# A change to a kernel

A Trainium2 kernel in Tile for eight cores. Each change is traced through the code before it is run; then its result is given, and at the end why.

## The inputs

From the reference program:

~~~python
kernel_name = 'mk_adj_preln_d2_adj_r2_54a78e'
~~~

The reference program's inputs, by name, type and shape, before any split over the cores:

~~~text
x: bfloat16 [8, 1024, 256]
adj: bfloat16 [8, 1024, 1024]
L0_gnn_W: bfloat16 [256, 512]
L1_gnn_W1: bfloat16 [512, 256]
L1_gnn_b1: bfloat16 [512]
L1_gnn_gamma: bfloat16 [512]
L1_gnn_beta: bfloat16 [512]
L1_gnn_W2: bfloat16 [256, 512]
L1_gnn_b2: bfloat16 [256]
~~~

## The kernel

This version passes the check below.

~~~python
from contextlib import ExitStack
from concourse import mybir, bass
from concourse.masks import make_identity
from concourse.libnrt import ArmIdentity
from concourse.kernels.custom_comms.operand import get_peer_info
ACT = mybir.ActivationFunctionType
ALU = mybir.AluOpType
dt = mybir.dt
BF, F32 = dt.bfloat16, dt.float32
ET = mybir.EngineType
NT, J4 = 8, 4
TINY = 1.1754944e-38
EPS = 1e-5
def input_shard_spec():
    b = ("core_a", "core_b", "hbm")
    return {"x": (b, None, None), "adj": (b, None, None)}
def _to_rank0(arm):
    base = arm.logical - arm.logical % 8
    for k in range(128):
        a = ArmIdentity(k, n=128)
        if a.logical == base:
            return get_peer_info(arm.pa, a.pa)
    raise AssertionError("rank 0 not found")
def kernel(tc, ins, outs):
    nc = tc.nc
    v, sc, gp, te = nc.vector, nc.scalar, nc.gpsimd, nc.tensor
    out = outs[0]
    x_d, adj_d = ins["x"], ins["adj"]
    with ExitStack() as es:
        sb = es.enter_context(tc.sbuf_pool(name="sb", bufs=1))
        sm = es.enter_context(tc.sbuf_pool(name="sm", bufs=4))
        sj = es.enter_context(tc.sbuf_pool(name="sj", bufs=1))
        psA = es.enter_context(tc.psum_pool(name="psA", bufs=4))
        psG = es.enter_context(tc.psum_pool(name="psG", bufs=1))
        def T(shape, d, name):
            return sb.tile([128] + list(shape), d, name=name)
        warm = T([2], F32, "warm")
        v.memset(warm[:], 1.0)
        eps_t = T([1], F32, "eps_t")
        v.memset(eps_t[:], EPS)
        sc.activation(warm[:, 1:2], warm[:, 0:1], ACT.Sqrt)
        ident = T([128], F32, "ident")
        make_identity(nc, ident[:])
        x_sb = [T([2, 256], BF, f"xin{J}") for J in range(4)]
        xv = x_d[0].rearrange("(J p b) f -> J p b f", p=128, b=2)
        for J in range(4):
            nc.sync.dma_start(out=x_sb[J][:], in_=xv[J])
        W0 = T([2, 512], BF, "W0")
        nc.sync.dma_start(out=W0[:], in_=ins["L0_gnn_W"].rearrange("(ob p) k -> p ob k", p=128))
        adj = [T([2, 1024], BF, f"adj{J}") for J in range(4)]
        av = adj_d[0].rearrange("(J p b) e -> J p b e", p=128, b=2)
        for J in range(4):
            nc.sync.dma_start(out=adj[J][:], in_=av[J])
        W1 = T([2, 2, 256], BF, "W1")
        nc.sync.dma_start(out=W1[:], in_=ins["L1_gnn_W1"].rearrange("(hb p b) o -> p hb b o", p=128, b=2))
        W2 = T([2, 512], BF, "W2")
        nc.sync.dma_start(out=W2[:], in_=ins["L1_gnn_W2"].rearrange("(ob p) k -> p ob k", p=128))
        b1b = T([2, 2], BF, "b1b")
        gam = T([512], BF, "gam")
        bet = T([512], BF, "bet")
        b2b = T([256], BF, "b2b")
        gp.dma_start(out=gam[:], in_=ins["L1_gnn_gamma"][:].partition_broadcast(128))
        gp.dma_start(out=bet[:], in_=ins["L1_gnn_beta"][:].partition_broadcast(128))
        gp.dma_start(out=b2b[:], in_=ins["L1_gnn_b2"][:].partition_broadcast(128))
        gp.dma_start(out=b1b[:], in_=ins["L1_gnn_b1"].rearrange("(hb p b) -> p hb b", p=128, b=2))
        b1f = T([4], F32, "b1f")
        gp.tensor_copy(b1f[:], b1b[:].rearrange("p a b -> p (a b)"))
        ones = T([1], BF, "ones")
        gp.memset(ones[:], 1.0)
        def ptile():
            return psA.tile([128, 512], F32, name="w")
        def transpose_pairs(dst_ps, src_bf):
            te.transpose(dst_ps, src_bf.bitcast(F32), ident[:])
        def xt(t):
            return x_sb[t // 2][:, t % 2, :]
        mv1 = T([NT, 2], F32, "mv1")
        rs1 = T([NT], F32, "rs1")
        nm1 = T([NT], F32, "nm1")
        h1 = T([NT, 256], BF, "h1")
        hT = T([NT, 128, 2], BF, "hT")
        def ln_stats(src, mv):
            st = sm.tile([128, 6], F32, name="st")
            v.bn_stats(st[:], src)
            v.bn_aggr(mv, st[:])
        def ln_finish(mv, rs, nm, n):
            sd = sm.tile([128, n], F32, name="sd")
            sc.activation(sd[:], mv[:, :, 1], ACT.Sqrt, bias=eps_t[:, 0:1])
            v.reciprocal(rs, sd[:])
            v.scalar_tensor_tensor(nm, mv[:, :, 0], -1.0, rs, op0=ALU.mult, op1=ALU.mult)
        for J in range(4):
            for b in range(2):
                t = 2 * J + b
                ln_stats(xt(t), mv1[:, t, :])
            s = slice(2 * J, 2 * J + 2)
            ln_finish(mv1[:, s, :], rs1[:, s], nm1[:, s], 2)
            for b in range(2):
                t = 2 * J + b
                sc.activation(h1[:, t, :], xt(t), ACT.Relu, bias=nm1[:, t:t + 1], scale=rs1[:, t:t + 1])
        WT = T([2, 256, 2], BF, "WT")
        pw = ptile()
        for kb in range(2):
            for ob in range(2):
                transpose_pairs(pw[:, (kb * 2 + ob) * 128:(kb * 2 + ob + 1) * 128], W0[:, ob, kb * 256:(kb + 1) * 256])
        v.tensor_copy(WT[:].rearrange("p k o b -> p (k o b)").bitcast(F32), pw[:])
        z = T([NT, 257], BF, "z")
        gp.memset(z[:, :, 256:257], 1.0)
        u = T([NT, 256], F32, "u")
        for g4 in range(2):
            ph = ptile()
            for k in range(4):
                transpose_pairs(ph[:, k * 128:(k + 1) * 128], h1[:, g4 * 4 + k, :])
            v.tensor_copy(hT[:, g4 * 4:g4 * 4 + 4].rearrange("p t n b -> p (t n b)").bitcast(F32), ph[:])
        for t in range(NT):
            puz = ptile()
            for b in range(2):
                te.matmul(puz[:], lhsT=hT[:, t, :, b], rhs=WT[:, :, :, b].rearrange("p k o -> p (k o)"),
                          start=b == 0, stop=b == 1)
            sc.copy(u[:, t, :], puz[:, 0:256])
            v.tensor_copy(z[:, t, 0:256], puz[:, 256:512])
        adjT = [T([4, 128, 2], BF, f"adjT{t}") for t in range(NT)]
        H = [T([4, 128, 2], BF, f"H{t}") for t in range(NT)]
        HT = [T([4, 128, 2], BF, f"HT{t}") for t in range(NT)]
        for t in range(NT):
            pa = ptile()
            for Jp in range(4):
                transpose_pairs(pa[:, Jp * 128:(Jp + 1) * 128], adj[t // 2][:, t % 2, Jp * 256:(Jp + 1) * 256])
            dst = adjT[t][:].rearrange("p j i b -> p (j i b)").bitcast(F32)
            if t % 2:
                v.tensor_copy(dst, pa[:])
            else:
                sc.copy(dst, pa[:])
            v.tensor_scalar(H[t][:].rearrange("p j i b -> p (j i b)"), adj[t // 2][:, t % 2, :], 0.0, None,
                            op0=ALU.not_equal)
        x1 = T([NT, 256], F32, "x1")
        base = u
        h2 = T([NT, 256], BF, "h2")
        mv2 = T([NT, 2], F32, "mv2")
        rs2 = T([NT], F32, "rs2")
        nm2 = T([NT], F32, "nm2")
        rdeg = T([NT], F32, "rdeg")
        cnt = psA.tile([128, 512], F32, name="w")
        G = [psG.tile([128, 2, 256], F32, name=f"g{k}") for k in range(4)]
        def acc_mm(Gs, e, rhs, c, first, last):
            te.matmul(Gs[e // 2][:, e % 2, :], lhsT=H[c][:, e // 2, :, e % 2], rhs=rhs,
                      start=first and e % 2 == 0, stop=last, skip_group_check=True)
        for t in range(NT):
            pg = ptile()
            for tp in range(NT):
                te.matmul(pg[:, 0:257], lhsT=adjT[t][:, tp // 2, :, tp % 2], rhs=z[:, tp, :],
                          start=tp == 0, stop=tp == NT - 1)
            v.tensor_scalar(rdeg[:, t:t + 1], pg[:, 256:257], 1e-6, None, op0=ALU.max)
            v.reciprocal(rdeg[:, t:t + 1], rdeg[:, t:t + 1])
            tmp = sm.tile([128, 256], F32, name="tmp")
            v.scalar_tensor_tensor(tmp[:], pg[:, 0:256], rdeg[:, t:t + 1], u[:, t, :], op0=ALU.mult, op1=ALU.add)
            v.scalar_tensor_tensor(x1[:, t, :], tmp[:], 0.0, xt(t), op0=ALU.max, op1=ALU.add)
            ln_stats(x1[:, t, :], mv2[:, t, :])
            ln_finish(mv2[:, t:t + 1, :], rs2[:, t:t + 1], nm2[:, t:t + 1], 1)
            sc.activation(h2[:, t, :], x1[:, t, :], ACT.Relu, bias=nm2[:, t:t + 1], scale=rs2[:, t:t + 1])
            gp.tensor_tensor(base[:, t, :], x1[:, t, :], b2b[:], op=ALU.add)
            gp.tensor_tensor(base[:, t, :], base[:, t, :], h2[:, t, :], op=ALU.add)
        CG = 4
        for c in range(CG):
            for e in range(NT):
                acc_mm(G, e, h2[:, c, :], c, c == 0, False)
        for e in range(NT):
            for c in range(CG, NT):
                acc_mm(G, e, h2[:, c, :], c, False, c == NT - 1)
        for e in range(NT):
            for c in range(NT):
                te.matmul(cnt[:, e:e + 1], lhsT=H[c][:, e // 2, :, e % 2], rhs=ones[:],
                          start=c == 0 and e == 0, stop=c == NT - 1, skip_group_check=True)
        Be = T([NT], F32, "Be")
        v.tensor_scalar(Be[:], cnt[:, 0:NT], 1.0, None, op0=ALU.max)
        v.reciprocal(Be[:], Be[:])
        for t in range(NT):
            v.tensor_scalar(HT[t][:].rearrange("p j i b -> p (j i b)"),
                            adjT[t][:].rearrange("p j i b -> p (j i b)"), 0.0, None, op0=ALU.not_equal)
        m = T([NT, 257], BF, "m")
        gp.tensor_copy(m[:, :, 256:257].rearrange("p (j b) o -> p j (b o)", b=2), adjT[0][:, :, 0, :])
        def evac_edges(Gs, dst, w):
            for e in range(NT):
                if e % 2:
                    v.tensor_scalar(dst[:, e, 0:256], Gs[e // 2][:, e % 2, :], Be[:, e:e + 1], None, op0=ALU.mult)
                else:
                    sc.activation(dst[:, e, 0:256], Gs[e // 2][:, e % 2, :], ACT.Copy, scale=Be[:, e:e + 1])
        evac_edges(G, m, 257)
        W1T = T([4, 128, 2], BF, "W1T")
        pw1 = ptile()
        for hb in range(2):
            for b in range(2):
                k = hb * 2 + b
                transpose_pairs(pw1[:, k * 128:(k + 1) * 128], W1[:, hb, b, :])
        v.tensor_copy(W1T[:].rearrange("p k i b -> p (k i b)").bitcast(F32), pw1[:])
        gW = T([2, 512], F32, "gW")
        gWc = T([2, 512], BF, "gWc")
        S = T([2], F32, "S")
        tcol = T([2], F32, "tcol")
        for ob in range(2):
            junk = sj.tile([128, 512], F32, name="tmp2")
            v.scalar_tensor_tensor(gW[:, ob, :], W2[:, ob, :], 1.0, gam[:], op0=ALU.mult, op1=ALU.mult,
                                   accum_out=S[:, ob:ob + 1])
            v.scalar_tensor_tensor(junk[:], W2[:, ob, :], 1.0, bet[:], op0=ALU.mult, op1=ALU.mult,
                                   accum_out=tcol[:, ob:ob + 1])
        v.tensor_scalar(S[:], S[:], 1.0 / 512, None, op0=ALU.mult)
        for ob in range(2):
            v.tensor_scalar(gWc[:, ob, :], gW[:, ob, :], S[:, ob:ob + 1], None, op0=ALU.subtract)
        W2T = T([2, 257, 2], BF, "W2T")
        gp.memset(W2T[:, :, 256, :], 1.0 / 512)
        pw2 = ptile()
        for hb in range(2):
            for ob in range(2):
                k = hb * 2 + ob
                transpose_pairs(pw2[:, k * 128:(k + 1) * 128], gWc[:, ob, hb * 256:(hb + 1) * 256])
        v.tensor_copy(W2T[:, :, 0:256, :].rearrange("p h o b -> p h (o b)").bitcast(F32),
                      pw2[:].rearrange("p (h o) -> p h o", h=2))
        t_bc = T([256], F32, "t_bc")
        pt = ptile()
        for ob in range(2):
            te.matmul(pt[:, ob * 128:(ob + 1) * 128], lhsT=tcol[:, ob:ob + 1].to_broadcast([128, 128]), rhs=ident[:],
                      start=ob == 0, stop=ob == 1, skip_group_check=True)
        v.tensor_copy(t_bc[:], pt[:, 0:256])
        Dn = T([NT], F32, "Dn")
        q = h1
        qT = hT
        r = T([4, 1024], BF, "r")
        r2 = T([4, 1024], BF, "r2")
        for t in range(NT):
            pq = ptile()
            for e in range(NT):
                te.matmul(pq[:, 0:257], lhsT=HT[t][:, e // 2, :, e % 2], rhs=m[:, e, :],
                          start=e == 0, stop=e == NT - 1)
            pos = sm.tile([128, 1], F32, name="pos")
            rec = sm.tile([128, 1], F32, name="rec")
            v.tensor_scalar(rec[:], pq[:, 256:257], TINY, None, op0=ALU.max)
            v.tensor_scalar(pos[:], pq[:, 256:257], 0.0, None, op0=ALU.is_gt)
            v.reciprocal(rec[:], rec[:])
            v.tensor_tensor(Dn[:, t:t + 1], rec[:], pos[:], op=ALU.mult)
            sc.activation(q[:, t, :], pq[:, 0:256], ACT.Copy, scale=Dn[:, t:t + 1])
        for g4 in range(2):
            pT = ptile()
            for k in range(4):
                transpose_pairs(pT[:, k * 128:(k + 1) * 128], q[:, g4 * 4 + k, :])
            v.tensor_copy(qT[:, g4 * 4:g4 * 4 + 4].rearrange("p t n b -> p (t n b)").bitcast(F32), pT[:])
            cs = slice(g4 * 512, g4 * 512 + 512)
            for k in range(4):
                py = ptile()
                for b in range(2):
                    te.matmul(py[:], lhsT=W1T[:, k, :, b],
                              rhs=qT[:, g4 * 4:g4 * 4 + 4, :, b].rearrange("p t n -> p (t n)"),
                              start=b == 0, stop=b == 1)
                sc.activation(r[:, k, cs], py[:], ACT.Relu, bias=b1f[:, k:k + 1])
                v.tensor_tensor(r2[:, k, cs], r[:, k, cs], r[:, k, cs], op=ALU.mult)
        xw2 = T([NT, 256], BF, "xw2")
        for t in range(NT):
            px = ptile()
            ts = slice(t * 128, t * 128 + 128)
            for k in range(4):
                te.matmul(px[:, 0:257], lhsT=r[:, k, ts], rhs=W2T[:, k // 2, :, k % 2], start=k == 0, stop=k == 3,
                          skip_group_check=True)
            for k in range(4):
                te.matmul(px[:, 257:258], lhsT=r2[:, k, ts], rhs=ones[:], start=False, stop=k == 3,
                          skip_group_check=True)
            mean = sm.tile([128, 4], F32, name="mean")
            v.tensor_copy(mean[:, 0:2], px[:, 256:258])
            v.tensor_tensor(mean[:, 2:3], mean[:, 0:1], mean[:, 0:1], op=ALU.mult)
            v.scalar_tensor_tensor(mean[:, 3:4], mean[:, 1:2], 1.0 / 512, mean[:, 2:3], op0=ALU.mult,
                                   op1=ALU.subtract)
            v.tensor_scalar(mean[:, 3:4], mean[:, 3:4], 0.0, None, op0=ALU.max)
            sd = sm.tile([128, 1], F32, name="sd3")
            sc.activation(sd[:], mean[:, 3:4], ACT.Sqrt, bias=eps_t[:, 0:1])
            v.reciprocal(sd[:], sd[:])
            v.scalar_tensor_tensor(xw2[:, t, :], px[:, 0:256], sd[:], t_bc[:], op0=ALU.mult, op1=ALU.add)
        G2 = [psG.tile([128, 2, 256], F32, name=f"g{k}") for k in range(4)]
        for c in range(CG):
            for e in range(NT):
                acc_mm(G2, e, xw2[:, c, :], c, c == 0, False)
        for e in range(NT):
            for c in range(CG, NT):
                acc_mm(G2, e, xw2[:, c, :], c, False, c == NT - 1)
        m2 = T([NT, 256], BF, "m2")
        evac_edges(G2, m2, 256)
        o_sb = [T([2, 256], BF, f"o{J}") for J in range(4)]
        recv = [T([8, 2, 256], BF, f"recv{J}") for J in range(4)]
        for t in range(NT):
            po = ptile()
            for e in range(NT):
                te.matmul(po[:, 0:256], lhsT=HT[t][:, e // 2, :, e % 2], rhs=m2[:, e, :],
                          start=e == 0, stop=e == NT - 1)
            v.scalar_tensor_tensor(o_sb[t // 2][:, t % 2, :], po[:, 0:256], Dn[:, t:t + 1], base[:, t, :],
                                   op0=ALU.mult, op1=ALU.add)
        ov = out.rearrange("r (J p b) f -> J p r b f", p=128, b=2)
        with tc.collective(replica_groups=[list(range(8))], shared_outs=[a[:] for a in recv], sems=4) as cc:
            for arm in tc.SwitchCoreId([ET.Pool], n=128):
                rank = arm.logical % 8
                if rank:
                    peer = _to_rank0(arm)
                    for J in range(4):
                        cc.remote_dma(recv[J][:, rank], o_sb[J][:], remote_sem=cc.sems[J],
                                      pid=peer.peer_pid, routing_id=peer.peer_routing_id,
                                      dma_engine_mask=peer.peer_dma_mask)
                else:
                    cc.wait_entry_barrier(synchronizes=[recv[0][:]])
                    total = 0
                    for k in range(128):
                        a = ArmIdentity(k, n=128)
                        if a.logical // 8 == arm.logical // 8 and a.logical != arm.logical:
                            total += bin(get_peer_info(a.pa, arm.pa).peer_dma_mask).count("1")
                    for J in range(4):
                        cc.wait_inc(cc.sems[J], total, acquire=[recv[J][:]])
            pid = nc.sync.partition_id()
            with tc.If(pid == 0):
                for J in range(4):
                    nc.sync.dma_start(out=ov[J][:, 0], in_=o_sb[J][:])
                    nc.sync.dma_start(out=ov[J][:, 1:8], in_=recv[J][:, 1:8])
~~~

## The check

Each version is built for the chip and then run in the instruction-level simulator with its race detector on. The run must end, and the outputs must be finite and agree with the reference within bounds. A version can fail by a data race, a semaphore race, a deadlock, NaN or inf, wrong values, a read of memory that it has not written, or a refusal by the build. The simulator fills memory that was never written with NaN and refuses most reads of bytes that still belong to an earlier tile. Tile gives a tile its slot at its first write; tiles of one tag take their slots in the order in which the code first writes them, while other ready work may be reordered; a deadlock over slots is found when the kernel is built.

## Change 1, to the kernel above

~~~diff
--- before.py
+++ after.py
@@ -23,61 +23,75 @@
     raise AssertionError("rank 0 not found")
 def kernel(tc, ins, outs):
     nc = tc.nc
+    with tc.manual_schedule(engines={ET.PE}):
+        _compute(tc, nc, ins, outs)
+def _compute(tc, nc, ins, outs):
     v, sc, gp, te = nc.vector, nc.scalar, nc.gpsimd, nc.tensor
     out = outs[0]
-    x_d, adj_d = ins["x"], ins["adj"]
     with ExitStack() as es:
         sb = es.enter_context(tc.sbuf_pool(name="sb", bufs=1))
         sm = es.enter_context(tc.sbuf_pool(name="sm", bufs=4))
-        sj = es.enter_context(tc.sbuf_pool(name="sj", bufs=1))
         psA = es.enter_context(tc.psum_pool(name="psA", bufs=4))
         psG = es.enter_context(tc.psum_pool(name="psG", bufs=1))
         def T(shape, d, name):
             return sb.tile([128] + list(shape), d, name=name)
-        warm = T([2], F32, "warm")
-        v.memset(warm[:], 1.0)
+        def ptile():
+            return psA.tile([128, 512], F32, name="w")
+        def gtile(k):
+            return psG.tile([128, 2, 256], F32, name=f"g{k}")
+        wrm = T([256], BF, "wrm")
+        v.memset(wrm[:], 1.0)
         eps_t = T([1], F32, "eps_t")
         v.memset(eps_t[:], EPS)
-        sc.activation(warm[:, 1:2], warm[:, 0:1], ACT.Sqrt)
+        act_w = T([1], F32, "act_w")
+        sc.activation(act_w[:], eps_t[:], ACT.Sqrt)
         ident = T([128], F32, "ident")
         make_identity(nc, ident[:])
         x_sb = [T([2, 256], BF, f"xin{J}") for J in range(4)]
-        xv = x_d[0].rearrange("(J p b) f -> J p b f", p=128, b=2)
+        xv = ins["x"][0].rearrange("(J p b) f -> J p b f", p=128, b=2)
         for J in range(4):
             nc.sync.dma_start(out=x_sb[J][:], in_=xv[J])
         W0 = T([2, 512], BF, "W0")
         nc.sync.dma_start(out=W0[:], in_=ins["L0_gnn_W"].rearrange("(ob p) k -> p ob k", p=128))
         adj = [T([2, 1024], BF, f"adj{J}") for J in range(4)]
-        av = adj_d[0].rearrange("(J p b) e -> J p b e", p=128, b=2)
+        av = ins["adj"][0].rearrange("(J p b) e -> J p b e", p=128, b=2)
         for J in range(4):
             nc.sync.dma_start(out=adj[J][:], in_=av[J])
         W1 = T([2, 2, 256], BF, "W1")
         nc.sync.dma_start(out=W1[:], in_=ins["L1_gnn_W1"].rearrange("(hb p b) o -> p hb b o", p=128, b=2))
         W2 = T([2, 512], BF, "W2")
         nc.sync.dma_start(out=W2[:], in_=ins["L1_gnn_W2"].rearrange("(ob p) k -> p ob k", p=128))
-        b1b = T([2, 2], BF, "b1b")
-        gam = T([512], BF, "gam")
-        bet = T([512], BF, "bet")
         b2b = T([256], BF, "b2b")
-        gp.dma_start(out=gam[:], in_=ins["L1_gnn_gamma"][:].partition_broadcast(128))
-        gp.dma_start(out=bet[:], in_=ins["L1_gnn_beta"][:].partition_broadcast(128))
-        gp.dma_start(out=b2b[:], in_=ins["L1_gnn_b2"][:].partition_broadcast(128))
-        gp.dma_start(out=b1b[:], in_=ins["L1_gnn_b1"].rearrange("(hb p b) -> p hb b", p=128, b=2))
-        b1f = T([4], F32, "b1f")
-        gp.tensor_copy(b1f[:], b1b[:].rearrange("p a b -> p (a b)"))
+        nc.sync.dma_start(out=b2b[:], in_=ins["L1_gnn_b2"][:].partition_broadcast(128))
+        par = T([3, 2, 2], BF, "par")
+        for k, nm in enumerate(("L1_gnn_b1", "L1_gnn_gamma", "L1_gnn_beta")):
+            nc.sync.dma_start(out=par[:, k], in_=ins[nm].rearrange("(hb p b) -> p hb b", p=128, b=2))
+        parf = T([3, 4], F32, "parf")
+        gp.tensor_copy(parf[:].rearrange("p k h -> p (k h)"), par[:].rearrange("p k h b -> p (k h b)"))
+        gmS = T([4], BF, "gmS")
+        gp.tensor_scalar(gmS[:], parf[:, 1, :], 1.0 / 512, None, op0=ALU.mult)
         ones = T([1], BF, "ones")
         gp.memset(ones[:], 1.0)
-        def ptile():
-            return psA.tile([128, 512], F32, name="w")
-        def transpose_pairs(dst_ps, src_bf):
+        pwarm = ptile()
+        for k in range(14):
+            te.matmul(pwarm[:, 0:256], lhsT=wrm[:, 0:128], rhs=wrm[:], start=True, stop=True)
+        def tr(dst_ps, src_bf):
             te.transpose(dst_ps, src_bf.bitcast(F32), ident[:])
         def xt(t):
             return x_sb[t // 2][:, t % 2, :]
+        def adjrow(t):
+            return adj[t // 2][:, t % 2, :]
         mv1 = T([NT, 2], F32, "mv1")
         rs1 = T([NT], F32, "rs1")
         nm1 = T([NT], F32, "nm1")
         h1 = T([NT, 256], BF, "h1")
         hT = T([NT, 128, 2], BF, "hT")
+        WT = T([2, 256, 2], BF, "WT")
+        uz = T([NT, 513], BF, "uz")
+        gp.memset(uz[:, :, 512:513], 1.0)
+        adjT = [T([4, 128, 2], BF, f"adjT{t}") for t in range(NT)]
+        H = [T([4, 128, 2], BF, f"H{t}") for t in range(NT)]
+        HT = T([NT, 4, 128, 2], BF, "HT")
         def ln_stats(src, mv):
             st = sm.tile([128, 6], F32, name="st")
             v.bn_stats(st[:], src)
@@ -87,160 +101,187 @@
             sc.activation(sd[:], mv[:, :, 1], ACT.Sqrt, bias=eps_t[:, 0:1])
             v.reciprocal(rs, sd[:])
             v.scalar_tensor_tensor(nm, mv[:, :, 0], -1.0, rs, op0=ALU.mult, op1=ALU.mult)
-        for J in range(4):
-            for b in range(2):
-                t = 2 * J + b
+        def ln1(J):
+            for t in (2 * J, 2 * J + 1):
                 ln_stats(xt(t), mv1[:, t, :])
             s = slice(2 * J, 2 * J + 2)
             ln_finish(mv1[:, s, :], rs1[:, s], nm1[:, s], 2)
+            for t in (2 * J, 2 * J + 1):
+                sc.activation(h1[:, t, :], xt(t), ACT.Relu, bias=nm1[:, t:t + 1], scale=rs1[:, t:t + 1])
+        def h1T(J):
+            ph = ptile()
+            for k in range(2):
+                tr(ph[:, k * 128:(k + 1) * 128], h1[:, J * 2 + k, :])
+            v.tensor_copy(hT[:, J * 2:J * 2 + 2].rearrange("p t n b -> p (t n b)").bitcast(F32), ph[:, 0:256])
+        def uzmm(t):
+            pu = ptile()
             for b in range(2):
-                t = 2 * J + b
-                sc.activation(h1[:, t, :], xt(t), ACT.Relu, bias=nm1[:, t:t + 1], scale=rs1[:, t:t + 1])
-        WT = T([2, 256, 2], BF, "WT")
+                te.matmul(pu[:], lhsT=hT[:, t, :, b], rhs=WT[:, :, :, b].rearrange("p k o -> p (k o)"),
+                          start=b == 0, stop=b == 1)
+            if t % 3 == 2:
+                v.tensor_copy(uz[:, t, 0:512], pu[:])
+            else:
+                sc.copy(uz[:, t, 0:512], pu[:])
+        def adj_T(t):
+            pa = gtile(t % 4)[:].rearrange("p a b -> p (a b)")
+            for Jp in range(4):
+                tr(pa[:, Jp * 128:(Jp + 1) * 128], adjrow(t)[:, Jp * 256:(Jp + 1) * 256])
+            dst = adjT[t][:].rearrange("p j i b -> p (j i b)").bitcast(F32)
+            if t % 2:
+                v.tensor_copy(dst, pa)
+            else:
+                sc.copy(dst, pa)
+        def mkH(t):
+            v.tensor_scalar(H[t][:].rearrange("p j i b -> p (j i b)"), adjrow(t), 0.0, None, op0=ALU.not_equal)
+        def mkHT(t):
+            v.tensor_scalar(HT[:, t].rearrange("p j i b -> p (j i b)"),
+                            adjT[t][:].rearrange("p j i b -> p (j i b)"), 0.0, None, op0=ALU.not_equal)
+        for J in range(4):
+            ln1(J)
         pw = ptile()
         for kb in range(2):
             for ob in range(2):
-                transpose_pairs(pw[:, (kb * 2 + ob) * 128:(kb * 2 + ob + 1) * 128], W0[:, ob, kb * 256:(kb + 1) * 256])
-        v.tensor_copy(WT[:].rearrange("p k o b -> p (k o b)").bitcast(F32), pw[:])
-        z = T([NT, 257], BF, "z")
-        gp.memset(z[:, :, 256:257], 1.0)
-        u = T([NT, 256], F32, "u")
-        for g4 in range(2):
-            ph = ptile()
-            for k in range(4):
-                transpose_pairs(ph[:, k * 128:(k + 1) * 128], h1[:, g4 * 4 + k, :])
-            v.tensor_copy(hT[:, g4 * 4:g4 * 4 + 4].rearrange("p t n b -> p (t n b)").bitcast(F32), ph[:])
-        for t in range(NT):
-            puz = ptile()
-            for b in range(2):
-                te.matmul(puz[:], lhsT=hT[:, t, :, b], rhs=WT[:, :, :, b].rearrange("p k o -> p (k o)"),
-                          start=b == 0, stop=b == 1)
-            sc.copy(u[:, t, :], puz[:, 0:256])
-            v.tensor_copy(z[:, t, 0:256], puz[:, 256:512])
-        adjT = [T([4, 128, 2], BF, f"adjT{t}") for t in range(NT)]
-        H = [T([4, 128, 2], BF, f"H{t}") for t in range(NT)]
-        HT = [T([4, 128, 2], BF, f"HT{t}") for t in range(NT)]
-        for t in range(NT):
-            pa = ptile()
-            for Jp in range(4):
-                transpose_pairs(pa[:, Jp * 128:(Jp + 1) * 128], adj[t // 2][:, t % 2, Jp * 256:(Jp + 1) * 256])
-            dst = adjT[t][:].rearrange("p j i b -> p (j i b)").bitcast(F32)
-            if t % 2:
-                v.tensor_copy(dst, pa[:])
-            else:
-                sc.copy(dst, pa[:])
-            v.tensor_scalar(H[t][:].rearrange("p j i b -> p (j i b)"), adj[t // 2][:, t % 2, :], 0.0, None,
-                            op0=ALU.not_equal)
+                k = kb * 2 + ob
+                tr(pw[:, k * 128:(k + 1) * 128], W0[:, ob, kb * 256:(kb + 1) * 256])
+        sc.copy(WT[:].rearrange("p k o b -> p (k o b)").bitcast(F32), pw[:])
+        h1T(0)
+        h1T(1)
+        for t in range(4):
+            uzmm(t)
+        h1T(2)
+        adj_T(0)
+        h1T(3)
+        adj_T(1)
+        for t in range(4, 8):
+            uzmm(t)
+        adj_T(2)
+        adj_T(3)
         x1 = T([NT, 256], F32, "x1")
-        base = u
+        base = T([NT, 256], F32, "base")
         h2 = T([NT, 256], BF, "h2")
         mv2 = T([NT, 2], F32, "mv2")
         rs2 = T([NT], F32, "rs2")
         nm2 = T([NT], F32, "nm2")
-        rdeg = T([NT], F32, "rdeg")
-        cnt = psA.tile([128, 512], F32, name="w")
-        G = [psG.tile([128, 2, 256], F32, name=f"g{k}") for k in range(4)]
-        def acc_mm(Gs, e, rhs, c, first, last):
-            te.matmul(Gs[e // 2][:, e % 2, :], lhsT=H[c][:, e // 2, :, e % 2], rhs=rhs,
-                      start=first and e % 2 == 0, stop=last, skip_group_check=True)
-        for t in range(NT):
+        deg = T([NT], F32, "deg")
+        def agg(t):
             pg = ptile()
             for tp in range(NT):
-                te.matmul(pg[:, 0:257], lhsT=adjT[t][:, tp // 2, :, tp % 2], rhs=z[:, tp, :],
+                te.matmul(pg[:, 0:257], lhsT=adjT[t][:, tp // 2, :, tp % 2], rhs=uz[:, tp, 256:513],
                           start=tp == 0, stop=tp == NT - 1)
-            v.tensor_scalar(rdeg[:, t:t + 1], pg[:, 256:257], 1e-6, None, op0=ALU.max)
-            v.reciprocal(rdeg[:, t:t + 1], rdeg[:, t:t + 1])
+            v.tensor_scalar(deg[:, t:t + 1], pg[:, 256:257], 1e-6, None, op0=ALU.max)
+            v.reciprocal(deg[:, t:t + 1], deg[:, t:t + 1])
             tmp = sm.tile([128, 256], F32, name="tmp")
-            v.scalar_tensor_tensor(tmp[:], pg[:, 0:256], rdeg[:, t:t + 1], u[:, t, :], op0=ALU.mult, op1=ALU.add)
+            v.scalar_tensor_tensor(tmp[:], pg[:, 0:256], deg[:, t:t + 1], uz[:, t, 0:256], op0=ALU.mult,
+                                   op1=ALU.add)
             v.scalar_tensor_tensor(x1[:, t, :], tmp[:], 0.0, xt(t), op0=ALU.max, op1=ALU.add)
             ln_stats(x1[:, t, :], mv2[:, t, :])
             ln_finish(mv2[:, t:t + 1, :], rs2[:, t:t + 1], nm2[:, t:t + 1], 1)
             sc.activation(h2[:, t, :], x1[:, t, :], ACT.Relu, bias=nm2[:, t:t + 1], scale=rs2[:, t:t + 1])
             gp.tensor_tensor(base[:, t, :], x1[:, t, :], b2b[:], op=ALU.add)
             gp.tensor_tensor(base[:, t, :], base[:, t, :], h2[:, t, :], op=ALU.add)
-        CG = 4
-        for c in range(CG):
+        def acc_mm(Gs, e, rhs, c, first, last):
+            te.matmul(Gs[e // 2][:, e % 2, :], lhsT=H[c][:, e // 2, :, e % 2], rhs=rhs,
+                      start=first and e % 2 == 0, stop=last, skip_group_check=True)
+        def gc(Gs, src, c):
             for e in range(NT):
-                acc_mm(G, e, h2[:, c, :], c, c == 0, False)
+                acc_mm(Gs, e, src[:, c, :], c, c == 0, False)
+        def ge(Gs, src, cs, after=None):
+            for e in range(NT):
+                for c in cs:
+                    acc_mm(Gs, e, src[:, c, :], c, False, c == cs[-1])
+                if after:
+                    after(e)
+        for t in range(4):
+            mkH(t)
+        agg(0)
+        adj_T(4)
+        agg(1)
+        adj_T(5)
+        mkH(4)
+        mkH(5)
+        agg(2)
+        adj_T(6)
+        agg(3)
+        adj_T(7)
+        mkH(6)
+        mkH(7)
+        G = [gtile(k) for k in range(4)]
+        junk = T([NT, 128], BF, "junk")
+        cnt = T([NT], F32, "cnt")
+        gc(G, h2, 0)
+        for t in range(4, 8):
+            agg(t)
+            if t < 7:
+                gc(G, h2, t - 3)
+            mkHT(2 * t - 8)
+            mkHT(2 * t - 7)
         for e in range(NT):
-            for c in range(CG, NT):
-                acc_mm(G, e, h2[:, c, :], c, False, c == NT - 1)
-        for e in range(NT):
-            for c in range(NT):
-                te.matmul(cnt[:, e:e + 1], lhsT=H[c][:, e // 2, :, e % 2], rhs=ones[:],
-                          start=c == 0 and e == 0, stop=c == NT - 1, skip_group_check=True)
+            sc.activation(junk[:], HT[:, :, e // 2, :, e % 2], ACT.Copy, accum_out=cnt[:, e:e + 1])
         Be = T([NT], F32, "Be")
-        v.tensor_scalar(Be[:], cnt[:, 0:NT], 1.0, None, op0=ALU.max)
+        v.tensor_scalar(Be[:], cnt[:], 1.0, None, op0=ALU.max)
         v.reciprocal(Be[:], Be[:])
-        for t in range(NT):
-            v.tensor_scalar(HT[t][:].rearrange("p j i b -> p (j i b)"),
-                            adjT[t][:].rearrange("p j i b -> p (j i b)"), 0.0, None, op0=ALU.not_equal)
         m = T([NT, 257], BF, "m")
         gp.tensor_copy(m[:, :, 256:257].rearrange("p (j b) o -> p j (b o)", b=2), adjT[0][:, :, 0, :])
-        def evac_edges(Gs, dst, w):
-            for e in range(NT):
+        def edge_evac(Gs, dst):
+            def f(e):
+                src = Gs[e // 2][:, e % 2, :]
                 if e % 2:
-                    v.tensor_scalar(dst[:, e, 0:256], Gs[e // 2][:, e % 2, :], Be[:, e:e + 1], None, op0=ALU.mult)
+                    v.tensor_scalar(dst[:, e, 0:256], src, Be[:, e:e + 1], None, op0=ALU.mult)
                 else:
-                    sc.activation(dst[:, e, 0:256], Gs[e // 2][:, e % 2, :], ACT.Copy, scale=Be[:, e:e + 1])
-        evac_edges(G, m, 257)
+                    sc.activation(dst[:, e, 0:256], src, ACT.Copy, scale=Be[:, e:e + 1])
+            return f
+        gc(G, h2, 4)
+        gc(G, h2, 5)
+        ge(G, h2, (6, 7), edge_evac(G, m))
         W1T = T([4, 128, 2], BF, "W1T")
         pw1 = ptile()
-        for hb in range(2):
-            for b in range(2):
-                k = hb * 2 + b
-                transpose_pairs(pw1[:, k * 128:(k + 1) * 128], W1[:, hb, b, :])
+        for k in range(4):
+            tr(pw1[:, k * 128:(k + 1) * 128], W1[:, k // 2, k % 2, :])
         v.tensor_copy(W1T[:].rearrange("p k i b -> p (k i b)").bitcast(F32), pw1[:])
-        gW = T([2, 512], F32, "gW")
-        gWc = T([2, 512], BF, "gWc")
-        S = T([2], F32, "S")
-        tcol = T([2], F32, "tcol")
-        for ob in range(2):
-            junk = sj.tile([128, 512], F32, name="tmp2")
-            v.scalar_tensor_tensor(gW[:, ob, :], W2[:, ob, :], 1.0, gam[:], op0=ALU.mult, op1=ALU.mult,
-                                   accum_out=S[:, ob:ob + 1])
-            v.scalar_tensor_tensor(junk[:], W2[:, ob, :], 1.0, bet[:], op0=ALU.mult, op1=ALU.mult,
-                                   accum_out=tcol[:, ob:ob + 1])
-        v.tensor_scalar(S[:], S[:], 1.0 / 512, None, op0=ALU.mult)
-        for ob in range(2):
-            v.tensor_scalar(gWc[:, ob, :], gW[:, ob, :], S[:, ob:ob + 1], None, op0=ALU.subtract)
-        W2T = T([2, 257, 2], BF, "W2T")
-        gp.memset(W2T[:, :, 256, :], 1.0 / 512)
+        W2T = T([2, 256, 2], BF, "W2T")
+        gWT = T([2, 256, 2], BF, "gWT")
         pw2 = ptile()
         for hb in range(2):
             for ob in range(2):
                 k = hb * 2 + ob
-                transpose_pairs(pw2[:, k * 128:(k + 1) * 128], gWc[:, ob, hb * 256:(hb + 1) * 256])
-        v.tensor_copy(W2T[:, :, 0:256, :].rearrange("p h o b -> p h (o b)").bitcast(F32),
-                      pw2[:].rearrange("p (h o) -> p h o", h=2))
+                tr(pw2[:, k * 128:(k + 1) * 128], W2[:, ob, hb * 256:(hb + 1) * 256])
+        sc.copy(W2T[:].rearrange("p h o b -> p (h o b)").bitcast(F32), pw2[:])
+        def w2prep():
+            pst = ptile()
+            S_bc = T([256], F32, "S_bc")
+            for j in range(2):
+                for k in range(4):
+                    col = gmS[:, k:k + 1] if j == 0 else par[:, 2, k // 2, k % 2:k % 2 + 1]
+                    te.matmul(pst[:, j * 256:(j + 1) * 256], lhsT=col.to_broadcast([128, 128]),
+                              rhs=W2T[:, k // 2, :, k % 2], start=j == 0 and k == 0, stop=k == 3,
+                              skip_group_check=True)
+            sc.copy(S_bc[:], pst[:, 0:256])
+            sc.copy(t_bc[:], pst[:, 256:512])
+            for k in range(4):
+                v.scalar_tensor_tensor(gWT[:, k // 2, :, k % 2], W2T[:, k // 2, :, k % 2], parf[:, 1, k:k + 1],
+                                       S_bc[:], op0=ALU.mult, op1=ALU.subtract)
         t_bc = T([256], F32, "t_bc")
-        pt = ptile()
-        for ob in range(2):
-            te.matmul(pt[:, ob * 128:(ob + 1) * 128], lhsT=tcol[:, ob:ob + 1].to_broadcast([128, 128]), rhs=ident[:],
-                      start=ob == 0, stop=ob == 1, skip_group_check=True)
-        v.tensor_copy(t_bc[:], pt[:, 0:256])
         Dn = T([NT], F32, "Dn")
-        q = h1
-        qT = hT
+        q = T([NT, 256], BF, "q")
+        qT = T([NT, 128, 2], BF, "qT")
         r = T([4, 1024], BF, "r")
         r2 = T([4, 1024], BF, "r2")
-        for t in range(NT):
+        def qmm(t):
             pq = ptile()
             for e in range(NT):
-                te.matmul(pq[:, 0:257], lhsT=HT[t][:, e // 2, :, e % 2], rhs=m[:, e, :],
+                te.matmul(pq[:, 0:257], lhsT=HT[:, t, e // 2, :, e % 2], rhs=m[:, e, :],
                           start=e == 0, stop=e == NT - 1)
-            pos = sm.tile([128, 1], F32, name="pos")
             rec = sm.tile([128, 1], F32, name="rec")
             v.tensor_scalar(rec[:], pq[:, 256:257], TINY, None, op0=ALU.max)
-            v.tensor_scalar(pos[:], pq[:, 256:257], 0.0, None, op0=ALU.is_gt)
             v.reciprocal(rec[:], rec[:])
-            v.tensor_tensor(Dn[:, t:t + 1], rec[:], pos[:], op=ALU.mult)
+            v.tensor_scalar(Dn[:, t:t + 1], pq[:, 256:257], 0.0, rec[:], op0=ALU.is_gt, op1=ALU.mult)
             sc.activation(q[:, t, :], pq[:, 0:256], ACT.Copy, scale=Dn[:, t:t + 1])
-        for g4 in range(2):
+        def q_T(g4):
             pT = ptile()
             for k in range(4):
-                transpose_pairs(pT[:, k * 128:(k + 1) * 128], q[:, g4 * 4 + k, :])
+                tr(pT[:, k * 128:(k + 1) * 128], q[:, g4 * 4 + k, :])
             v.tensor_copy(qT[:, g4 * 4:g4 * 4 + 4].rearrange("p t n b -> p (t n b)").bitcast(F32), pT[:])
+        def y1(g4):
             cs = slice(g4 * 512, g4 * 512 + 512)
             for k in range(4):
                 py = ptile()
@@ -248,67 +289,103 @@
                     te.matmul(py[:], lhsT=W1T[:, k, :, b],
                               rhs=qT[:, g4 * 4:g4 * 4 + 4, :, b].rearrange("p t n -> p (t n)"),
                               start=b == 0, stop=b == 1)
-                sc.activation(r[:, k, cs], py[:], ACT.Relu, bias=b1f[:, k:k + 1])
+                if k % 2:
+                    v.tensor_scalar(r[:, k, cs], py[:], parf[:, 0, k:k + 1], 0.0, op0=ALU.add, op1=ALU.max)
+                else:
+                    sc.activation(r[:, k, cs], py[:], ACT.Relu, bias=parf[:, 0, k:k + 1])
                 v.tensor_tensor(r2[:, k, cs], r[:, k, cs], r[:, k, cs], op=ALU.mult)
+        rs3 = T([NT], F32, "rs3")
+        def stats(g4):
+            pst = ptile()
+            for k in range(4):
+                for j in range(2):
+                    for i in range(4):
+                        t = g4 * 4 + i
+                        src = (r, r2)[j]
+                        te.matmul(pst[:, j * 4 + i:j * 4 + i + 1], lhsT=src[:, k, t * 128:t * 128 + 128],
+                                  rhs=ones[:], start=k == 0 and j == 0 and i == 0, stop=k == 3,
+                                  skip_group_check=True)
+            mom = sm.tile([128, 2, 4], F32, name="mom")
+            var = sm.tile([128, 4], F32, name="var")
+            v.tensor_scalar(mom[:], pst[:, 0:8].rearrange("p (j i) -> p j i", j=2), 1.0 / 512, None, op0=ALU.mult)
+            v.tensor_tensor(var[:], mom[:, 0, :], mom[:, 0, :], op=ALU.mult)
+            v.tensor_tensor(var[:], mom[:, 1, :], var[:], op=ALU.subtract)
+            v.tensor_scalar(var[:], var[:], 0.0, None, op0=ALU.max)
+            sc.activation(var[:], var[:], ACT.Sqrt, bias=eps_t[:, 0:1])
+            v.reciprocal(rs3[:, g4 * 4:g4 * 4 + 4], var[:])
         xw2 = T([NT, 256], BF, "xw2")
-        for t in range(NT):
+        def xw2mm(t):
             px = ptile()
-            ts = slice(t * 128, t * 128 + 128)
-            for k in range(4):
-                te.matmul(px[:, 0:257], lhsT=r[:, k, ts], rhs=W2T[:, k // 2, :, k % 2], start=k == 0, stop=k == 3,
-                          skip_group_check=True)
-            for k in range(4):
-                te.matmul(px[:, 257:258], lhsT=r2[:, k, ts], rhs=ones[:], start=False, stop=k == 3,
-                          skip_group_check=True)
-            mean = sm.tile([128, 4], F32, name="mean")
-            v.tensor_copy(mean[:, 0:2], px[:, 256:258])
-            v.tensor_tensor(mean[:, 2:3], mean[:, 0:1], mean[:, 0:1], op=ALU.mult)
-            v.scalar_tensor_tensor(mean[:, 3:4], mean[:, 1:2], 1.0 / 512, mean[:, 2:3], op0=ALU.mult,
-                                   op1=ALU.subtract)
-            v.tensor_scalar(mean[:, 3:4], mean[:, 3:4], 0.0, None, op0=ALU.max)
-            sd = sm.tile([128, 1], F32, name="sd3")
-            sc.activation(sd[:], mean[:, 3:4], ACT.Sqrt, bias=eps_t[:, 0:1])
-            v.reciprocal(sd[:], sd[:])
-            v.scalar_tensor_tensor(xw2[:, t, :], px[:, 0:256], sd[:], t_bc[:], op0=ALU.mult, op1=ALU.add)
-        G2 = [psG.tile([128, 2, 256], F32, name=f"g{k}") for k in range(4)]
-        for c in range(CG):
-            for e in range(NT):
-                acc_mm(G2, e, xw2[:, c, :], c, c == 0, False)
-        for e in range(NT):
-            for c in range(CG, NT):
-                acc_mm(G2, e, xw2[:, c, :], c, False, c == NT - 1)
+            for k in range(4):
+                te.matmul(px[:, 0:256], lhsT=r[:, k, t * 128:t * 128 + 128], rhs=gWT[:, k // 2, :, k % 2],
+                          start=k == 0, stop=k == 3)
+            v.scalar_tensor_tensor(xw2[:, t, :], px[:, 0:256], rs3[:, t:t + 1], t_bc[:], op0=ALU.mult, op1=ALU.add)
+        for t in range(5):
+            qmm(t)
+            if t == 0:
+                w2prep()
+        q_T(0)
+        for t in range(5, 8):
+            qmm(t)
+        y1(0)
+        q_T(1)
+        xw2mm(0)
+        stats(0)
+        xw2mm(1)
+        y1(1)
+        xw2mm(2)
+        xw2mm(3)
+        stats(1)
+        G2 = [gtile(k) for k in range(4)]
+        xw2mm(4)
+        gc(G2, xw2, 0)
+        xw2mm(5)
+        gc(G2, xw2, 1)
+        xw2mm(6)
+        gc(G2, xw2, 2)
+        xw2mm(7)
+        gc(G2, xw2, 3)
         m2 = T([NT, 256], BF, "m2")
-        evac_edges(G2, m2, 256)
-        o_sb = [T([2, 256], BF, f"o{J}") for J in range(4)]
-        recv = [T([8, 2, 256], BF, f"recv{J}") for J in range(4)]
+        ge(G2, xw2, (4, 5, 6, 7), edge_evac(G2, m2))
+        chunks = [(0, 1), (1, 1), (2, 2), (4, 2), (6, 2)]
+        where = {t0 + i: (k, i) for k, (t0, n) in enumerate(chunks) for i in range(n)}
+        o_sb = [T([n, 256], BF, f"o{t0}") for t0, n in chunks]
+        recv = [T([8, n, 256], BF, f"recv{t0}") for t0, n in chunks]
         for t in range(NT):
             po = ptile()
             for e in range(NT):
-                te.matmul(po[:, 0:256], lhsT=HT[t][:, e // 2, :, e % 2], rhs=m2[:, e, :],
+                te.matmul(po[:, 0:256], lhsT=HT[:, t, e // 2, :, e % 2], rhs=m2[:, e, :],
                           start=e == 0, stop=e == NT - 1)
-            v.scalar_tensor_tensor(o_sb[t // 2][:, t % 2, :], po[:, 0:256], Dn[:, t:t + 1], base[:, t, :],
+            k, i = where[t]
+            v.scalar_tensor_tensor(o_sb[k][:, i, :], po[:, 0:256], Dn[:, t:t + 1], base[:, t, :],
                                    op0=ALU.mult, op1=ALU.add)
         ov = out.rearrange("r (J p b) f -> J p r b f", p=128, b=2)
-        with tc.collective(replica_groups=[list(range(8))], shared_outs=[a[:] for a in recv], sems=4) as cc:
+        def dst(k, lo, hi):
+            t0, n = chunks[k]
+            return ov[t0 // 2][:, lo:hi, t0 % 2:t0 % 2 + n, :]
+        with tc.collective(replica_groups=[list(range(8))], shared_outs=[a[:] for a in recv],
+                           sems=len(chunks)) as cc:
             for arm in tc.SwitchCoreId([ET.Pool], n=128):
                 rank = arm.logical % 8
                 if rank:
                     peer = _to_rank0(arm)
-                    for J in range(4):
-                        cc.remote_dma(recv[J][:, rank], o_sb[J][:], remote_sem=cc.sems[J],
+                    for k in range(len(chunks)):
+                        cc.remote_dma(recv[k][:, rank], o_sb[k][:], remote_sem=cc.sems[k],
                                       pid=peer.peer_pid, routing_id=peer.peer_routing_id,
                                       dma_engine_mask=peer.peer_dma_mask)
                 else:
                     cc.wait_entry_barrier(synchronizes=[recv[0][:]])
                     total = 0
-                    for k in range(128):
-                        a = ArmIdentity(k, n=128)
+                    for a in (ArmIdentity(k, n=128) for k in range(128)):
                         if a.logical // 8 == arm.logical // 8 and a.logical != arm.logical:
                             total += bin(get_peer_info(a.pa, arm.pa).peer_dma_mask).count("1")
-                    for J in range(4):
-                        cc.wait_inc(cc.sems[J], total, acquire=[recv[J][:]])
+                    for k in range(len(chunks)):
+                        cc.wait_inc(cc.sems[k], total, acquire=[recv[k][:]])
             pid = nc.sync.partition_id()
             with tc.If(pid == 0):
-                for J in range(4):
-                    nc.sync.dma_start(out=ov[J][:, 0], in_=o_sb[J][:])
-                    nc.sync.dma_start(out=ov[J][:, 1:8], in_=recv[J][:, 1:8])
+                nc.sync.dma_start(out=dst(0, 0, 1), in_=o_sb[0][:].unsqueeze(1))
+                nc.sync.dma_start(out=dst(1, 0, 1), in_=o_sb[1][:].unsqueeze(1))
+                for k in range(len(chunks)):
+                    nc.sync.dma_start(out=dst(k, 1, 8), in_=recv[k][:, 1:8])
+                    if k > 1:
+                        nc.sync.dma_start(out=dst(k, 0, 1), in_=o_sb[k][:].unsqueeze(1))
~~~

### Trace

1. Hunks in order.
 - `tc.manual_schedule(engines={ET.PE})` wraps `_compute`, which fixes the TensorE order to the code's order. Pool `sj` goes.
 - `wrm`, `act_w` and `gtile` arrive. `b2b` and the new `par` load through `nc.sync`; `parf` and `gmS` come from them.
 - `pwarm` runs 14 throwaway matmuls into tag `w`.
 - `u` and `z` merge into bf16 `uz` [8,513]. `HT` becomes one tile. `adj_T` uses tags g0..g3.
 - `agg` and `gc` interleave. `cnt` moves from PSUM to an ACT `accum_out`.
 - `ge` evacuates each edge block as soon as it stops.
 - `w2prep` builds `S_bc`, `t_bc` and `gWT` by matmul.
 - `stats` writes the new `rs3`; `xw2mm` reads it; the calls of both are interleaved.
 - Five output chunks replace four, with five semaphores.

2. Parameter loads. `par[:, k]` is [128,2,2] bf16, from 512 values split as (hb p b). HWDGE may not cast. The old code put the same vectors into bf16 tiles and then widened `b1b` to F32 with a separate copy, so bf16 sources fit the printed code. `gmS` is gamma times 2^-9, which loses nothing in bf16 normals. `parf[:, 0, k]` with k = hb*2+b holds hidden hb*256+2p+b, the partition order of the matmul output `py` of that k in `y1`. The indices agree.

3. Is SBUF still large enough? The large tiles come to 200,256 bytes per partition, small `sb` tiles to about 640, and pool `sm` to 4*(1024+5*32) = 4,736. That is 205,632 bytes against about 212,992, a margin near 7 KiB. No refusal is seen here.

4. Do the g tags deadlock under a fixed TensorE order? `adj_T(0..3)` takes g0..g3 and each tile is copied out in the same helper. `adj_T(4..7)` takes them again, and `G` is first written at `gc(G, h2, 0)`, after `adj_T(7)`. `G` ends with `ge(G, h2, (6, 7), ...)`, and `G2` starts after that. Every `ptile` is consumed inside its own helper, so four `w` slots never hold five tiles whose readers come later in the code. No cycle.

5. Accumulation in `G`. For c = 0, e = 0 starts bank 0 and e = 1 writes the other half without a start, so it meets clear bits and overwrites; e = 2 starts bank 1; e = 7 is the last and does not start. Then c = 1, 2, 3 run inside the `agg` loop, 4 and 5 after it, 6 and 7 in `ge`. Each chunk is added once, and only c = 0 clears.

6. Does the early evacuation collide? After e = 0 stops, ACT reads bank 0 while the next matmul, e = 1, writes bank 0. The Trainium skill's PSUM page makes that pair on one bank and quadrant an error. Tile orders any same-bank pair of two engines within a tensor, so the e = 1 matmul waits for the ACT read. That read needs `Be`, which depends on `cnt`, `HT` and `adjT` only, all earlier. The wait ends.

7. `cnt`. `HT[p, t, j, i, b]` is nonzero where node (t, i) meets edge column j*256+2p+b. `sc.activation(junk[:], HT[:, :, e // 2, :, e % 2], ...)` sums 8*128 values per partition, the count that the old matmul gave. `cnt` is F32 and junk has the same [8,128] shape. All eight `mkHT` calls occur at t = 4..7 (0,1 up to 6,7), before the sums. Closed.

8. `w2prep`. It is called after `qmm(0)`; `t_bc` is bound before that call. `pst` is one bank; the start is only at j = 0, k = 0, so j = 1 finds clear bits. `gWT` = W2T*gamma - S_bc equals the old centred weight. Its four writes cover hb 0,1 and b 0,1. Before `xw2mm(0)` all is written.

9. `qmm` and `y1`. `qmm(0..4)` precede `q_T(0)`, which reads q tiles 0..3. `qmm(5..7)` precede `q_T(1)`, which reads 4..7. `y1(0)` fills `r` and `r2` columns 0..511. So `xw2mm(0)` has its `r`. What of its other operands?

10. `rs3`. The only allocation is `rs3 = T([NT], F32, "rs3")`; no memset follows. The only writer is in `stats`: `v.reciprocal(rs3[:, g4 * 4:g4 * 4 + 4], var[:])`. The reader is in `xw2mm`: `v.scalar_tensor_tensor(xw2[:, t, :], px[:, 0:256], rs3[:, t:t + 1], t_bc[:], ...)`. The calls are traced as `y1(0)`, `q_T(1)`, `xw2mm(0)`, `stats(0)`, `xw2mm(1)`.
 At `xw2mm(0)` the read of `rs3[:, 0:1]` is recorded when no instruction has written `rs3` at all. `stats(0)` comes next and writes columns 0..3.

11. Could scheduling rescue that read? Dependencies are taken from the traced access history: a read followed by a write is a write-after-read edge, so the reciprocal of `stats(0)` is held behind the read. `manual_schedule` names only TensorE, and in its order too the px matmuls come before those of `stats(0)`. Reordering ready work may not cross this edge, so on every schedule column 0 is read unwritten.
 The tile gets its slot at its first write, so the read precedes even that. Were the bytes read, they would be NaN, reaching `xw2[:, 0, :]` and through `gc(G2, xw2, 0)` every edge. The refusal of an unwritten read comes before that.

12. The other trips. `xw2mm(1..3)` follow `stats(0)`, which wrote columns 0..3. `xw2mm(4..7)` follow `stats(1)`, which wrote 4..7 from `r` of `y1(1)`. Only t = 0 is out of order. Inside `stats`, one start at k = j = i = 0 and eight separate columns are sound.

13. Output. The chunks (0,1), (1,1), (2,2), (4,2), (6,2) cover t = 0..7 once. `dst(k, 0, 1)` is [128,1,n,256], matching `unsqueeze(1)`. Five semaphores match five transfers. No second fault is seen here.

14. Weighing. The read of `rs3[:, 0:1]` before any write is certain on every schedule and nothing else found comes earlier. The forecast is an unwritten read; a build-time complaint about the tile having no slot, or NaN, would be other faces of the same fault.

Verdict before the run: it reads memory that it has not written, or goes out of bounds (chance of passing: 3 in 100).

### Result

The version read memory that it had not written, or went out of bounds.

~~~text
concourse.bass_interp.WorkerFailure: Worker process crashed during simulation: 1 (exit code 1), 2 (exit code 1), 3 (exit code 1), 4 (exit code 1), 5 (exit code 1), 6 (exit code 1), 7 (exit code 1), 8 (exit code 1)
Worker 1 raised RuntimeError: Attempt to read data for sbuf tensor rs3_670 (id: 106) accessed memory that's uninitialized
(The other workers' errors are in this exception's `raised`, and on stderr.)
~~~

## Trying a fix

Step 10 found this fault. The message's `rs3_670` is the tile `rs3`, which `xw2mm(0)` reads at column 0 before `stats(0)`, its first writer, is traced. All eight workers crashed. The repair can put `stats(0)` ahead of `xw2mm(0)`; its inputs are complete after `y1(0)`.

~~~diff
--- before.py
+++ after.py
@@ -330,6 +330,6 @@
         y1(0)
         q_T(1)
+        stats(0)
         xw2mm(0)
-        stats(0)
         xw2mm(1)
         y1(1)
~~~

With the swap, `stats(0)` writes `rs3` columns 0..3 before `xw2mm(0)` to `xw2mm(3)` read them, and `stats(1)` still precedes `xw2mm(4)`. Each `ptile` is still consumed inside its helper, so the four `w` slots gain no cycle, and no space is added. What remains is a second fault that the first one hid, in the edge sums, the bf16 `uz` or the five output chunks; none was found in the trace. Chance of passing: 88 in 100.

The patched version passed the check.

The pass confirms the order: `stats(0)` now writes columns 0 to 3 before `xw2mm(0)` reads one. It does not show a chip's behaviour, as the patched version was not run there. The patch cures the fault and gives up only the early TensorE place of `xw2mm(0)`. The forecast's "Each `ptile` is still consumed inside its helper" is false: `pw`, `pw1` and `pw2` are copied out outside helpers, and nothing reads `pwarm`.

## Why change 1 failed

The check refuses most reads of memory that the version has not written, this VectorE read among them, and the traced order decides which write a read can depend on. Before the change, each trip of the loop computed its own `sd` just before use.

A chip would be harmed too (not run): the failing code scales row tile 0 of `xw2` by leftover SBUF bytes, and `gc(G2, xw2, 0)` spreads the result to the edges.

The trace in hindsight. Steps 10 and 11 decided it: one writer of `rs3`, one earlier reader, and an edge that no reordering crosses. The first result settles the doubt in step 14: neither a build complaint nor NaN came first. The count in step 3 holds. With each tile padded to a multiple of 32 bytes per partition, and with `wrm`, `ident` and `b2b` among the large tiles, the large ones sum to 200,256; `par`, `parf`, `gmS`, `ones`, `eps_t`, `act_w`, the LN columns, `deg`, `cnt`, `Be`, `Dn` and `rs3` sum to 640. The build succeeded, so space was enough. Step 4 is too broad in "Every `ptile` is consumed inside its own helper", the wording that the forecast of the try repeats. Its conclusion stands, since no later reader holds those slots and the version was built. Step 1 is also inexact on `gWT`: matmuls build the sums behind `S_bc` and `t_bc`, but `gWT` is written by the four `v.scalar_tensor_tensor` instructions of `w2prep`. The patched version passed, so the check found no second fault behind the first.

To carry over. When helpers are split out and their calls interleaved, check for each tile that one helper writes and another reads that every part is written by a call traced before the first call that reads that part, the first trip above all.
